# A change to a kernel

A Trainium2 kernel in Tile for eight cores. Each change is traced through the code before it is run; then its result is given, and at the end why.

## The inputs

From the reference program:

~~~python
kernel_name = 'mk_macaron_d1_jaxref_r4_98a085'
_drawn_inputs = setup_float32
def setup_float32(seed: int=0):
    np.random.seed(seed)
    _w = jnp.asarray
    def _L0_attn_setup():
        import jax, jax.numpy as jnp
        import numpy as np
        B, T = (4, 512)
        D_MODEL = 256
        N_HEADS = 8
        HEAD_DIM = 64
        KV_LRANK = 64
        def _orthogonalize_per_head(w):
            chunks = w.reshape(N_HEADS, HEAD_DIM, D_MODEL)
            def ns(m):
                A = m @ m.T
                Bm = 1.5 * jnp.eye(HEAD_DIM, dtype=m.dtype) - 0.5 * A
                return Bm @ m
            return jax.vmap(ns)(chunks).reshape(w.shape)
        key = jax.random.key(0)
        ks = jax.random.split(key, 6)
        def lin(k, out_dim, in_dim):
            bound = 1.0 / np.sqrt(in_dim)
            return jax.random.uniform(k, (out_dim, in_dim), jnp.float32, -bound, bound)
        Wq = _orthogonalize_per_head(lin(ks[0], N_HEADS * HEAD_DIM, D_MODEL))
        return {'x': jax.random.normal(ks[1], (B, T, D_MODEL), jnp.float32), 'Wq': Wq, 'Wkv_down': lin(ks[2], KV_LRANK, D_MODEL), 'Wk_up': lin(ks[3], N_HEADS * HEAD_DIM, KV_LRANK), 'Wv_up': lin(ks[4], N_HEADS * HEAD_DIM, KV_LRANK), 'Wo': lin(ks[5], D_MODEL, N_HEADS * HEAD_DIM)}
    _L0_attn_in = _L0_attn_setup()
    def _L0_ffn_setup():
        import jax, jax.numpy as jnp
        import numpy as np
        B, S, H, I, E = (2, 1024, 256, 128, 8)
        key = jax.random.key(0)
        ks = jax.random.split(key, 5)
        scale_h = 1.0 / np.sqrt(H)
        scale_i = 1.0 / np.sqrt(I)
        return {'hidden_states': jax.random.normal(ks[0], (B, S, H), dtype=jnp.float32), 'gate_w': jax.random.normal(ks[1], (E, H), dtype=jnp.float32) * scale_h, 'w_gate': jax.random.normal(ks[2], (E, I, H), dtype=jnp.float32) * scale_h, 'w_up': jax.random.normal(ks[3], (E, I, H), dtype=jnp.float32) * scale_h, 'w_down': jax.random.normal(ks[4], (E, H, I), dtype=jnp.float32) * scale_i}
    _L0_ffn_in = _L0_ffn_setup()
    _d = {'L0_attn_x': _L0_attn_in['x'], 'L0_attn_Wq': _L0_attn_in['Wq'], 'L0_attn_Wkv_down': _L0_attn_in['Wkv_down'], 'L0_attn_Wk_up': _L0_attn_in['Wk_up'], 'L0_attn_Wv_up': _L0_attn_in['Wv_up'], 'L0_attn_Wo': _L0_attn_in['Wo'], 'L0_ffn_gate_w': _L0_ffn_in['gate_w'], 'L0_ffn_w_gate': _L0_ffn_in['w_gate'], 'L0_ffn_w_up': _L0_ffn_in['w_up'], 'L0_ffn_w_down': _L0_ffn_in['w_down']}
    _x0 = _d['L0_attn_x']
    _d['L0_attn_x'] = jax.random.normal(jax.random.fold_in(jax.random.key(0), 1), (4, 1024, 256), dtype=_x0.dtype)
    del _x0
    return _d
def setup_float32(seed=0):
    import zlib
    import numpy as np
    out = dict(_drawn_inputs(seed))
    spreads = {}
    factors = {'L0_attn_Wq': 3.989,
     'L0_attn_Wkv_down': 4.05,
     'L0_attn_Wk_up': 3.821,
     'L0_attn_Wv_up': 3.5,
     'L0_attn_Wo': 3.448}
    for name, (base, spread) in spreads.items():
        noise = np.random.default_rng([zlib.crc32(name.encode()), seed]).standard_normal(out[name].shape)
        drawn = base * np.exp(spread * noise) if base else spread * noise
        out[name] = jnp.asarray(drawn.astype(out[name].dtype))
    for name, factor in factors.items():
        out[name] = (out[name] * factor).astype(out[name].dtype)
    return out
def setup_inputs():
    return {k: jnp.asarray(v).astype(jnp.bfloat16) for k, v in setup_float32(0).items()}
~~~

## The kernel

This version passes the check below.

~~~python
import contextlib
import concourse.bass as bass
import concourse.tile as tile
from concourse import mybir
from concourse.libnrt import PhysicalAddress, get_dma_mask_from_physical, logical_to_physical_core_id
from concourse.masks import make_identity
F32 = mybir.dt.float32
BF = mybir.dt.bfloat16
HF = mybir.dt.float16
ALU = mybir.AluOpType
ACT = mybir.ActivationFunctionType
AX = mybir.AxisListType
ENG = mybir.EngineType
T = 4
D = 256
E = 8
SHIFT = 60.0
def _core(arm, rank):
    logical = arm.logical - arm.logical % 8 + rank
    phys = logical_to_physical_core_id(logical, arm.node_id_4)
    pa = PhysicalAddress.from_phys(phys, node_id=arm.node_id_4)
    return pa, get_dma_mask_from_physical(arm.pa.phys, phys)
def kernel(tc, ins, outs):
    nc = tc.nc
    v, s, g, pe = nc.vector, nc.scalar, nc.gpsimd, nc.tensor
    out = outs[0]
    x_d = ins["L0_attn_x"][:, :, :].flatten_outer_dims()
    with contextlib.ExitStack() as st:
        const = st.enter_context(tc.tile_pool(name="const", bufs=1))
        work = st.enter_context(tc.tile_pool(name="work", bufs=2))
        ps = st.enter_context(tc.tile_pool(name="ps", bufs=2, space=bass.MemoryType.PSUM))
        def bank(tag, name, shape, dt=F32):
            return ps.tile(list(shape), dt, name=name, tag=tag, bufs={"S": 3, "gut": 2}.get(tag, 1))
        x_sb = const.tile([128, T, D], BF, name="x_sb")
        x_v = x_d.rearrange("(p t) d -> p t d", t=T)
        wg_sb = const.tile([128, E, D], BF, name="wg_sb")
        wu_sb = const.tile([128, E, D], BF, name="wu_sb")
        gw_sb = const.tile([8, D], BF, name="gw_sb")
        wg_v = ins["L0_ffn_w_gate"][:, :, :].rearrange("e i d -> i e d")
        wu_v = ins["L0_ffn_w_up"][:, :, :].rearrange("e i d -> i e d")
        nc.sync.dma_start(out=x_sb[:, 0:2], in_=x_v[:, 0:2])
        nc.scalar.dma_start(out=x_sb[:, 2:4], in_=x_v[:, 2:4])
        nc.sync.dma_start(out=gw_sb[:], in_=ins["L0_ffn_gate_w"][:, :])
        nc.scalar.dma_start(out=wu_sb[:, 0:4], in_=wu_v[:, 0:4])
        nc.sync.dma_start(out=wg_sb[:, 0:4], in_=wg_v[:, 0:4])
        nc.scalar.dma_start(out=wu_sb[:, 4:8], in_=wu_v[:, 4:8])
        nc.sync.dma_start(out=wg_sb[:, 4:8], in_=wg_v[:, 4:8])
        wd_sb = const.tile([128, E, 2, 128], BF, name="wd_sb")
        nc.sync.dma_start(out=wd_sb[:], in_=ins["L0_ffn_w_down"][:, :, :].rearrange("e (h a) i -> h e a i", a=2))
        wkv_sb = const.tile([64, D], BF, name="wkv_sb")
        nc.sync.dma_start(out=wkv_sb[:], in_=ins["L0_attn_Wkv_down"][:, :])
        wq_sb = const.tile([128, 4, D], BF, name="wq_sb")
        nc.sync.dma_start(out=wq_sb[:], in_=ins["L0_attn_Wq"][:, :].rearrange("(j o) d -> o j d", o=128))
        warm = const.tile([128, 512], HF, name="warm")
        v.memset(warm[:], 1.0)
        idh = const.tile([128, 128], HF, name="idh")
        idb = const.tile([128, 128], BF, name="idb")
        make_identity(nc, idh[:])
        make_identity(nc, idb[:])
        mhalf = const.tile([128, T], F32, name="mhalf")
        g.memset(mhalf[:], -0.5)
        em8 = const.tile([128, E], F32, name="em8")
        g.iota(em8[:], pattern=[[1, E]], base=-E, channel_multiplier=0, allow_small_or_imprecise_dtypes=True)
        ones_h = warm[:, 0:128]
        bias_c = const.tile([128, 1], F32, name="bias_c")
        g.memset(bias_c[:], -SHIFT)
        wk_bd = const.tile([128, 4, 128], BF, name="wk_bd")
        wv_bd = const.tile([128, 4, 128], BF, name="wv_bd")
        g.memset(wk_bd[:], 0.0)
        g.memset(wv_bd[:], 0.0)
        for w_bd, nm in ((wk_bd, "L0_attn_Wk_up"), (wv_bd, "L0_attn_Wv_up")):
            src = ins[nm][:, :].rearrange("(j two o) r -> two o j r", two=2, o=64)
            for a in range(2):
                nc.sync.dma_start(out=w_bd[a * 64:(a + 1) * 64, :, a * 64:(a + 1) * 64], in_=src[a])
        wo_sb = const.tile([128, 2, 512], BF, name="wo_sb")
        nc.sync.dma_start(out=wo_sb[:], in_=ins["L0_attn_Wo"][:, :].rearrange("(a m) o -> m a o", a=2))
        CW = 256 + 2 * 66
        mine = const.tile([128, 2, CW], HF, name="mine")
        peer = const.tile([128, 2, CW], HF, name="peer")
        def latT(kv, kt):
            return kv[:, kt // 2, (kt % 2) * 128:(kt % 2 + 1) * 128]
        def ltok(kv, kt):
            o = 256 + (kt % 2) * 66
            return kv[:, kt // 2, o:o + 65]
        def ltoks(c):
            return mine[:, c, 256:].rearrange("p (t r) -> p t r", t=2)
        for c in range(2):
            g.memset(ltoks(c)[:, :, 64:66], 1.0)
        gath = const.tile([128, 8, T, D], BF, name="gath")
        osb = const.tile([128, T, D], BF, name="osb")
        cctx = tc.collective(replica_groups=[list(range(8))], shared_outs=[peer[:], gath[:]], sems=5)
        cc = st.enter_context(cctx)
        s.preload_act_table(ACT.Silu)
        pw = bank("S", "pw", [128, 512])
        for _ in range(9):
            pe.matmul(pw[:], lhsT=ones_h, rhs=warm[:], start=True, stop=True)
        def layernorm(src, n, nm, tag="misc", ev=None):
            stats = work.tile([128, n, 6], F32, name="stats" + nm)
            mv = work.tile([128, n, 2], F32, name="mv" + nm)
            vpe = work.tile([128, n], F32, name="vpe" + nm)
            rstd = work.tile([128, n], F32, name="rstd" + nm)
            xn = work.tile([128, n, D], HF, name="xn" + nm)
            for t in range(n):
                v.bn_stats(stats[:, t, :], src(t))
            for t in range(n):
                v.bn_aggr(mv[:, t, :], stats[:, t, :])
            v.tensor_scalar_add(vpe[:], mv[:, :, 1], 1e-5)
            g.tensor_tensor(out=rstd[:], in0=vpe[:], in1=mhalf[:, :n], op=ALU.pow)
            for t in range(n):
                v.tensor_scalar(out=xn[:, t, :], in0=src(t), scalar1=mv[:, t, 0:1], scalar2=rstd[:, t:t + 1],
                                op0=ALU.subtract, op1=ALU.mult)
            pt = bank(tag, "pt_x", [128, 2, n, 128], HF)
            for t in range(n):
                for c in range(2):
                    last = pe.transpose(pt[:, c, t, :], xn[:, t, c * 128:(c + 1) * 128], idh[:])
            xnT = work.tile([128, 2, n, 128], HF, name="xnT" + nm)
            (ev or v.tensor_copy)(xnT[:], pt[:])
            return xn, xnT, last
        def route(xn, xnT, n, nm, tag="misc", out=None):
            pl = bank(tag, "pl", [128, n, E])
            for t in range(n):
                for c in range(2):
                    pe.matmul(pl[:, t, :], lhsT=xnT[:, c, t, :], rhs=gwT[:, c, :], start=(c == 0), stop=(c == 1))
            mx = work.tile([128, n], F32, name="mx" + nm)
            v.tensor_reduce(out=mx[:], in_=pl[:], axis=AX.X, op=ALU.max)
            th = work.tile([128, n], F32, name="th" + nm)
            with tc.high_priority():
                s.activation(th[:], mx[:], ACT.Tanh, scale=0.5)
            eq = work.tile([128, n, E], F32, name="eq" + nm)
            v.tensor_tensor(out=eq[:], in0=pl[:], in1=mx[:].unsqueeze(2).to_broadcast([128, n, E]), op=ALU.is_equal)
            v.tensor_tensor(out=eq[:], in0=eq[:], in1=em8[:].unsqueeze(1).to_broadcast([128, n, E]), op=ALU.mult)
            rw = work.tile([128, n], F32, name="rw" + nm)
            v.tensor_scalar(out=rw[:], in0=th[:], scalar1=0.5, scalar2=0.5, op0=ALU.mult, op1=ALU.add)
            drw = work.tile([128, n, 128], HF, name="drw" + nm)
            for t in range(n):
                v.tensor_scalar_mul(drw[:, t, :], idh[:], rw[:, t:t + 1])
            px = bank(tag, "px", [128, 2, n, 128])
            for c in range(2):
                for t in range(n):
                    pe.matmul(px[:, c, t, :], lhsT=xn[:, t, c * 128:(c + 1) * 128], rhs=drw[:, t, :], start=True, stop=True)
            xsT = out[0] if out else work.tile([128, 2, n * 128], HF, name="xsT" + nm)
            v.tensor_copy(xsT if out else xsT[:], px[:].rearrange("p c t q -> p c (t q)"))
            sel = work.tile([128, n], F32, name="sel" + nm)
            v.tensor_reduce(out=sel[:], in_=eq[:], axis=AX.X, op=ALU.min)
            dsel = work.tile([128, n, 128], HF, name="dsel" + nm)
            for t in range(n):
                v.tensor_scalar_mul(dsel[:, t, :], idh[:], sel[:, t:t + 1])
            psel = bank(tag, "psel", [128, n * 128])
            pe.matmul(psel[:], lhsT=ones_h, rhs=dsel[:].rearrange("p t q -> p (t q)"), start=True, stop=True)
            selb = out[1] if out else work.tile([128, n * 128], BF, name="selb" + nm)
            with tc.high_priority():
                s.copy(selb if out else selb[:], psel[:])
            return xsT, selb
        def gate_up(pg, pu, e, xsT):
            for w, p in ((wgT, pg), (wuT, pu)):
                for c in range(2):
                    pe.matmul(p, lhsT=w[:, c, e, :], rhs=xsT[:, c, :], start=(c == 0), stop=(c == 1))
        class Experts:
            def __init__(self, xsT, selb, n, m, nm, tag, mul, silu=False):
                self.xsT, self.selb, self.n, self.m, self.nm, self.tag, self.mul, self.silu = xsT, selb, n, m, nm, tag, mul, silu
                self.steps = E // m
                self.h = {}
            def act(self, i):
                n, m, q, nm = self.n, self.m, self.n * 128, self.nm
                gu = bank(self.tag, "gu", [128, 2, m * q])
                for k in range(m):
                    gate_up(gu[:, 0, k * q:(k + 1) * q], gu[:, 1, k * q:(k + 1) * q], i * m + k, self.xsT)
                th = work.tile([128, m * q], BF, name="th" + nm)
                with tc.high_priority():
                    self.last = s.activation(th[:], gu[:, 0, :], ACT.Silu if self.silu else ACT.Tanh,
                                             scale=1.0 if self.silu else 0.5)
                um = work.tile([128, m, q], BF, name="um" + nm)
                for k in range(m):
                    v.scalar_tensor_tensor(out=um[:, k, :], in0=self.selb, scalar=float(i * m + k - E),
                                           in1=gu[:, 1, k * q:(k + 1) * q], op0=ALU.is_equal, op1=ALU.mult)
                ga = th
                if not self.silu:
                    ga = work.tile([128, m * q], BF, name="ga" + nm)
                    v.scalar_tensor_tensor(out=ga[:], in0=th[:], scalar=1.0, in1=gu[:, 0, :], op0=ALU.add, op1=ALU.mult)
                self.h[i] = h = work.tile([128, m * q], BF, name="h" + nm, bufs=3)
                eng = self.mul[i] if isinstance(self.mul, (list, tuple)) else self.mul
                eng.tensor_tensor(out=h[:], in0=um[:].rearrange("p i q -> p (i q)"), in1=ga[:], op=ALU.mult)
            def down(self, i):
                n, m, q = self.n, self.m, self.n * 128
                if i == 0:
                    self.py = bank("py", "py", [128, n, D])
                for k in range(m):
                    for t in range(n):
                        pe.matmul(self.py[:, t, :], lhsT=self.h[i][:, k * q + t * 128:k * q + (t + 1) * 128],
                                  rhs=wdT[:, i * m + k].rearrange("p a m -> p (a m)"),
                                  start=(i == 0 and k == 0 and t == 0), stop=(i == self.steps - 1 and k == m - 1),
                                  skip_group_check=True)
            def run(self, lo=0, hi=None):
                for i in range(lo, self.steps if hi is None else hi):
                    self.act(i)
                    if i:
                        self.down(i - 1)
                if hi is None:
                    self.down(self.steps - 1)
        def ffn_out(py, dst, src, n, k=0.25):
            for t in range(n):
                v.scalar_tensor_tensor(out=dst(t).rearrange("p (m a) -> p a m", a=2),
                                       in0=py[:, t, :].rearrange("p (a m) -> p a m", a=2), scalar=k,
                                       in1=src(t).rearrange("p (m a) -> p a m", a=2), op0=ALU.mult, op1=ALU.add)
        def tiles(buf, t0):
            return lambda t: buf[:, t0 + t, :]
        gwT = const.tile([128, 2, E], BF, name="gwT")
        pt = bank("gut", "pt_gw", [128, 2, E], BF)
        for c in range(2):
            pe.transpose(pt[:, c, :], gw_sb[:, c * 128:(c + 1) * 128], idb[:8, :8])
        s.copy(gwT[:], pt[:])
        wgT = const.tile([128, 2, E, 128], BF, name="wgT")
        wuT = const.tile([128, 2, E, 128], BF, name="wuT")
        wdT = const.tile([128, E, 2, 128], BF, name="wdT")
        def gu_weights(half):
            for dst, srct in ((wuT, wu_sb), (wgT, wg_sb)):
                pt = bank("S", "pt_w", [128, 2, 4, 128], BF)
                for e in range(4):
                    for c in range(2):
                        pe.transpose(pt[:, c, e, :], srct[:, 4 * half + e, c * 128:(c + 1) * 128], idb[:])
                for c in range(2):
                    s.copy(dst[:, c, 4 * half:4 * half + 4, :], pt[:, c])
        def d_weights(half):
            pt = bank("pc", "pt_wd", [128, 4, 2, 128], BF)
            for e in range(4):
                for a in range(2):
                    pe.transpose(pt[:, e, a, :], wd_sb[:, half * 4 + e, a, :], idb[:])
            (s.copy, v.tensor_copy)[half](wdT[:, half * 4:half * 4 + 4], pt[:])
        r1 = []
        xn, xnT, last_t = layernorm(tiles(x_sb, 0), 2, "a")
        r1.append(route(xn, xnT, 2, "a"))
        with tc.issue_after(last_t.ins):
            gu_weights(0)
        xn, xnT, _ = layernorm(tiles(x_sb, 2), 2, "a", "gut")
        r1.append(route(xn, xnT, 2, "a", "gut"))
        with tc.issue_after(last_t.ins):
            gu_weights(1)
            d_weights(0)
            d_weights(1)
        x1 = const.tile([128, T, D], F32, name="x1")
        qbd = const.tile([128, T, 4, 2, 128], HF, name="qbd")
        def project(c):
            ev = (s.copy, v.tensor_copy)[c]
            hn, hT, _ = layernorm(tiles(x1, 2 * c), 2, "a", "misc", ev)
            hTf = hT[:].rearrange("p c t q -> p c (t q)")
            pk = bank("gut", "pk", [128, 256])
            for cc2 in range(2):
                pe.matmul(pk[:], lhsT=wkvT[:, cc2].rearrange("p a r -> p (a r)"), rhs=hTf[:, cc2, :],
                          start=(cc2 == 0), stop=(cc2 == 1))
            ev(mine[:, c, 0:256], pk[:])
            pkt = bank("gut", "pkt", [128, 2, 64])
            for t in range(2):
                for cc2 in range(2):
                    pe.matmul(pkt[:, t, :], lhsT=hT[:, cc2, t, :], rhs=wkvT[:, cc2, 0, :], start=(cc2 == 0), stop=(cc2 == 1))
            ev(ltoks(c)[:, :, 0:64], pkt[:])
            for jj in range(2):
                pq = bank("gut", "pq", [128, 2, 2, 128])
                for i in range(2):
                    for cc2 in range(2):
                        pe.matmul(pq[:, i].rearrange("p t q -> p (t q)"), lhsT=m_sb[:, cc2, 2 * jj + i, :], rhs=hTf[:, cc2, :],
                                  start=(cc2 == 0), stop=(cc2 == 1))
                for a in range(2):
                    (s.copy, v.tensor_copy)[a](
                        qbd[a * 64:(a + 1) * 64, 2 * c:2 * c + 2, 2 * jj:2 * jj + 2, a, :].rearrange("p t i q -> p i t q"),
                        pq[a * 64:(a + 1) * 64])
        for a in range(2):
            v.memset(qbd[(1 - a) * 64:(2 - a) * 64, :, :, a, :], 0.0)
        wkvT = const.tile([128, 2, 2, 64], HF, name="wkvT")
        m_sb = const.tile([128, 2, 4, 128], HF, name="m_sb")
        fa = Experts(r1[0][0], r1[0][1][:], 2, 1, "e1", "S", g, True)
        fb = Experts(r1[1][0], r1[1][1][:], 2, 1, "e1", "S", (g,) * 6 + (v, v), True)
        fa.run()
        ffn_out(fa.py, tiles(x1, 0), tiles(x_sb, 0), 2, 0.5)
        pt = bank("gut", "pt_kv", [128, 2, 64], BF)
        for c in range(2):
            pe.transpose(pt[:, c, :], wkv_sb[:, c * 128:(c + 1) * 128], idb[:64, :64])
        for a in range(2):
            s.copy(wkvT[:, :, a, :], pt[:])
        for c in range(2):
            pm = bank("gut", "pm", [128, 4, 128])
            for j in range(4):
                pe.matmul(pm[:, j, :], lhsT=wq_sb[:, j, c * 128:(c + 1) * 128], rhs=wk_bd[:, j, :], start=True, stop=True)
            s.mul(m_sb[:, c], pm[:], 0.125)
        project(0)
        fb.run(0, 6)
        def send(i, c):
            for arm in tc.SwitchCoreId([ENG.Pool]):
                pa, mask = _core(arm, (arm.logical % 8) ^ 1)
                cc.remote_dma(peer[:, c], mine[:, c], remote_sem=cc.sems[i], pid=pa.pnc, routing_id=pa.rid,
                              dma_engine_mask=mask)
        ctxn = const.tile([128, T, 4, 128], HF, name="ctxn")
        recs = const.tile([128, T, 2, 2, 2], F32, name="recs")
        x2 = const.tile([128, T, D], F32, name="x2")
        class Group:
            def __init__(self, t, kv, combos):
                self.t, self.kv, self.combos = t, kv, combos
                sc = bank("S", "sc", [128, 2, 256])
                for i, (j, kt) in enumerate(combos):
                    pe.matmul(sc[:, i, :], lhsT=latT(kv, kt), rhs=qbd[:, t, j].rearrange("p a q -> p (a q)"),
                              start=True, stop=True)
                self.p = work.tile([128, 2, 2, 128], BF, name="p_sb", bufs=24)
                s.activation(self.p[:].rearrange("p i a q -> p i (a q)"), sc[:], ACT.Exp, bias=-SHIFT)
        def reduce(t, jp, groups):
            pc = bank("pc", "pc", [128, 2, 2, 65])
            for n, gr in enumerate(groups):
                for i, (j, kt) in enumerate(gr.combos):
                    for a in range(2):
                        pe.matmul(pc[:, j % 2, a, :], lhsT=gr.p[:, i, a, :], rhs=ltok(gr.kv, kt),
                                  start=(n == 0 and i == 0 and a == 0), stop=(n == len(groups) - 1), skip_group_check=True)
            rec = recs[:, t, jp]
            v.reciprocal(rec, pc[:, :, :, 64])
            v.tensor_tensor(out=ctxn[:, t, 2 * jp:2 * jp + 2, :].rearrange("p j (a r) -> p j a r", a=2),
                            in0=pc[:, :, :, 0:64], in1=rec.unsqueeze(3).to_broadcast([128, 2, 2, 64]), op=ALU.mult)
        def quarter(t, kv, jp, c):
            return [Group(t, kv, [(j, 2 * c), (j, 2 * c + 1)]) for j in (2 * jp, 2 * jp + 1)]
        send(0, 0)
        fb.run(6)
        with tc.issue_after(fb.last.ins):
            s.preload_act_table(ACT.Exp)
        ffn_out(fb.py, tiles(x1, 2), tiles(x_sb, 2), 2, 0.5)
        project(1)
        cc.wait_inc(cc.sems[0], 16, acquire=[peer[:, 0]])
        early = {}
        for kv in (mine, peer):
            for t in range(2):
                for jp in range(2):
                    early.setdefault((t, jp), []).extend(quarter(t, kv, jp, 0))
        send(1, 1)
        cc.wait_inc(cc.sems[1], 16, acquire=[peer[:, 1]])
        woT = const.tile([128, 4, 256], BF, name="woT")
        pt = bank("gut", "pt_wo", [128, 4, 256], BF)
        for j in range(4):
            for a in range(2):
                pe.transpose(pt[:, j, a * 128:(a + 1) * 128], wo_sb[:, a, j * 128:(j + 1) * 128], idb[:])
        v.tensor_copy(woT[:], pt[:])
        w2 = const.tile([128, 4, 256], HF, name="w2")
        for k in range(2):
            pm = bank("gut", "pw2", [128, 2, 256])
            for jj in range(2):
                j = 2 * k + jj
                pe.matmul(pm[:, jj, :], lhsT=wv_bd[:, j, :], rhs=woT[:, j, :], start=True, stop=True)
            v.tensor_copy(w2[:, 2 * k:2 * k + 2], pm[:])
        for t in range(2):
            for kv in (mine, peer):
                for jp in range(2):
                    early[t, jp].extend(quarter(t, kv, jp, 1))
            for jp in range(2):
                reduce(t, jp, early[t, jp])
        for t in range(2, T):
            for jp in range(2):
                reduce(t, jp, [gr for c in range(2) for kv in (mine, peer) for gr in quarter(t, kv, jp, c)])
        def at2(buf, t):
            sl = buf[:, t:t + 1] if isinstance(t, int) else buf[:, bass.ds(t, 1)]
            return sl.rearrange("p o d -> p (o d)") if len(buf.shape) == 3 else sl.rearrange("p o j r -> p (o j r)")
        def out_proj(t):
            ct = at2(ctxn, t)
            pt = bank("misc", "pt_c", [128, 4, 128], HF)
            for j in range(4):
                pe.transpose(pt[:, j, :], ct[:, j * 128:(j + 1) * 128], idh[:])
            ctT = work.tile([128, 4, 128], HF, name="ctT")
            v.tensor_copy(ctT[:], pt[:])
            po = bank("misc", "po", [128, 256])
            for j in range(4):
                pe.matmul(po[:], lhsT=ctT[:, j, :], rhs=w2[:, j, :], start=(j == 0), stop=(j == 3))
            v.tensor_tensor(out=at2(x2, t), in0=po[:], in1=at2(x1, t), op=ALU.add)
        xs_all = const.tile([128, T, 2, 128], HF, name="xs_all")
        sb_all = const.tile([128, T, 128], BF, name="sb_all")
        def chain(t):
            out_proj(t)
            xn, xnT, _ = layernorm(lambda _: at2(x2, t), 1, "b")
            route(xn, xnT, 1, "b", out=(at2(xs_all, t).rearrange("p (c q) -> p c q", c=2), at2(sb_all, t)))
        def ffn2(t, tag, silu=False, mul=g):
            f2 = Experts(at2(xs_all, t).rearrange("p (c q) -> p c q", c=2), at2(sb_all, t), 1, 2, "e2" + tag, tag, mul, silu)
            f2.t = t
            return f2
        def fin2(f2):
            ffn_out(f2.py, lambda _: at2(osb, f2.t), lambda _: at2(x2, f2.t), 1, 0.5 if f2.silu else 0.25)
        for t in range(T):
            with tc.high_priority():
                chain(t)
        ok = work.tile([128, T * 8], F32, name="ok")
        rf = recs[:].rearrange("p t i j a -> p (t i j a)")
        v.tensor_scalar(out=ok[:], in0=rf, scalar1=2.0 ** -100, scalar2=None, op0=ALU.is_ge)
        v.scalar_tensor_tensor(out=ok[:], in0=rf, scalar=2.0 ** 100, in1=ok[:], op0=ALU.is_le, op1=ALU.mult)
        okm = work.tile([128, 1], HF, name="okm")
        v.tensor_reduce(out=okm[:], in_=ok[:], axis=AX.X, op=ALU.min)
        pf = bank("py", "pf", [1, 1])
        pe.matmul(pf[:], lhsT=okm[:], rhs=ones_h[:, 0:1], start=True, stop=True)
        flag = const.tile([1, 1], mybir.dt.int32, name="flag")
        v.tensor_copy(flag[:], pf[:])
        for t in range(2):
            f2 = ffn2(t, "gut")
            f2.run()
            fin2(f2)
        def exact():
            qf = qbd[:].rearrange("p t j a q -> p (t j) a q")
            cf = ctxn[:].rearrange("p t j r -> p (t j) r")
            with tc.For_i(0, T) as t:
                with tc.For_i(0, 4) as j:
                    i = t * 4 + j
                    for a in range(2):
                        sp = []
                        mxs = work.tile([128, 2], F32, name="mxs")
                        for h, kv in enumerate((mine, peer)):
                            sq = bank("S", "sq", [128, 2, 256])
                            for c in range(2):
                                pe.matmul(sq[:, c, :], lhsT=qf[:, bass.ds(i, 1), a, :].rearrange("p o q -> p (o q)"),
                                          rhs=kv[:, c, 0:256], start=True, stop=True)
                            v.tensor_reduce(out=mxs[:, h:h + 1], in_=sq[:].rearrange("p c k -> p (c k)"), axis=AX.X, op=ALU.max)
                            sp.append(sq)
                        nm = work.tile([128, 1], F32, name="nmx")
                        v.tensor_reduce(out=nm[:], in_=mxs[:], axis=AX.X, op=ALU.max, negate=True)
                        pt = bank("gut", "pt_p", [128, 8, 128], BF)
                        for h in range(2):
                            pq = work.tile([128, 512], BF, name="pq_sb")
                            s.activation(pq[:], sp[h][:].rearrange("p c k -> p (c k)"), ACT.Exp, bias=nm[:])
                            for k in range(4):
                                pe.transpose(pt[:, 4 * h + k, :], pq[:, k * 128:(k + 1) * 128], idb[:])
                        pT = work.tile([128, 8, 128], BF, name="pT_sb")
                        v.tensor_copy(pT[:], pt[:])
                        po = bank("pc", "pcx", [128, 65])
                        for k in range(8):
                            pe.matmul(po[:], lhsT=pT[:, k, :], rhs=ltok((mine, peer)[k // 4], k % 4), start=(k == 0), stop=(k == 7))
                        rc = work.tile([128, 1], F32, name="rcx")
                        v.reciprocal(rc[:], po[:, 64:65])
                        v.tensor_scalar(out=cf[:, bass.ds(i, 1), a * 64:(a + 1) * 64].rearrange("p o r -> p (o r)"),
                                        in0=po[:, 0:64], scalar1=rc[:], scalar2=None, op0=ALU.mult)
                chain(t)
                f2 = ffn2(t, "gut")
                f2.run()
                fin2(f2)
        count = nc.values_load(flag[0:1, 0:1], min_val=0, max_val=128)
        with tc.If(count < 128):
            exact()
        of = out[:, :, :].flatten_outer_dims().rearrange("(r p t) d -> r p t d", r=8, t=T)
        def gather(i, lo, hi):
            for arm in tc.SwitchCoreId([ENG.Pool, ENG.SP]):
                r = arm.logical % 8
                if r == 0:
                    nc.sync.dma_start(out=of[0][:, lo:hi], in_=osb[:, lo:hi])
                    n = sum(get_dma_mask_from_physical(_core(arm, q)[0].phys, arm.pa.phys).bit_count() for q in range(1, 8))
                    cc.wait_inc(cc.sems[2 + i], n, acquire=[gath[:, :, lo:hi]])
                    for q in range(1, 8, 2):
                        q2 = min(q + 2, 8)
                        nc.sync.dma_start(out=of[q:q2, :, lo:hi].rearrange("r p t d -> p r t d"), in_=gath[:, q:q2, lo:hi])
                else:
                    pa, mask = _core(arm, 0)
                    cc.remote_dma(gath[:, r, lo:hi], osb[:, lo:hi], remote_sem=cc.sems[2 + i], pid=pa.pnc,
                                  routing_id=pa.rid, dma_engine_mask=mask)
        s.preload_act_table(ACT.Silu)
        gather(0, 0, 2)
        f2 = ffn2(2, "S", True)
        f2.run()
        fin2(f2)
        f3 = ffn2(3, "gut", True, (g, g, v, v))
        f3.run(0, 2)
        gather(1, 2, 3)
        f3.run(2)
        fin2(f3)
        gather(2, 3, 4)
def input_shard_spec():
    return {"L0_attn_x": (("core_a", "core_b"), "hbm", None)}
~~~

## The check

Each version is built for the chip and then run in the instruction-level simulator with its race detector on. The run must end, and the outputs must be finite and agree with the reference within bounds. A version can fail by a data race, a semaphore race, a deadlock, NaN or inf, wrong values, a read of memory that it has not written, or a refusal by the build. The simulator fills memory that was never written with NaN and refuses most reads of bytes that still belong to an earlier tile. Tile gives a tile its slot at its first write; tiles of one tag take their slots in the order in which the code first writes them, while other ready work may be reordered; a deadlock over slots is found when the kernel is built.

## Change 1, to the kernel above

~~~diff
--- before.py
+++ after.py
@@ -267,8 +267,8 @@
             v.memset(qbd[(1 - a) * 64:(2 - a) * 64, :, :, a, :], 0.0)
         wkvT = const.tile([128, 2, 2, 64], HF, name="wkvT")
         m_sb = const.tile([128, 2, 4, 128], HF, name="m_sb")
-        fa = Experts(r1[0][0], r1[0][1][:], 2, 1, "e1", "S", g, True)
-        fb = Experts(r1[1][0], r1[1][1][:], 2, 1, "e1", "S", (g,) * 6 + (v, v), True)
+        fa = Experts(r1[0][0], r1[0][1][:], 2, 1, "e1", "S", v, True)
+        fb = Experts(r1[1][0], r1[1][1][:], 2, 1, "e1", "S", (v, v, g, g, v, v, v, v), True)
         fa.run()
         ffn_out(fa.py, tiles(x1, 0), tiles(x_sb, 0), 2, 0.5)
         pt = bank("gut", "pt_kv", [128, 2, 64], BF)
@@ -389,9 +389,12 @@
         flag = const.tile([1, 1], mybir.dt.int32, name="flag")
         v.tensor_copy(flag[:], pf[:])
         for t in range(2):
-            f2 = ffn2(t, "gut")
+            f2 = ffn2(t, "gut", False, (g, v)[t])
             f2.run()
             fin2(f2)
+        f2 = ffn2(2, "S", False, v)
+        f2.run()
+        fin2(f2)
         def exact():
             qf = qbd[:].rearrange("p t j a q -> p (t j) a q")
             cf = ctxn[:].rearrange("p t j r -> p (t j) r")
@@ -447,16 +450,10 @@
                     pa, mask = _core(arm, 0)
                     cc.remote_dma(gath[:, r, lo:hi], osb[:, lo:hi], remote_sem=cc.sems[2 + i], pid=pa.pnc,
                                   routing_id=pa.rid, dma_engine_mask=mask)
-        s.preload_act_table(ACT.Silu)
-        gather(0, 0, 2)
-        f2 = ffn2(2, "S", True)
-        f2.run()
-        fin2(f2)
-        f3 = ffn2(3, "gut", True, (g, g, v, v))
-        f3.run(0, 2)
-        gather(1, 2, 3)
-        f3.run(2)
+        gather(0, 0, 3)
+        f3 = ffn2(3, "S", False, v)
+        f3.run()
         fin2(f3)
-        gather(2, 3, 4)
+        gather(1, 3, 4)
 def input_shard_spec():
     return {"L0_attn_x": (("core_a", "core_b"), "hbm", None)}
~~~

### Trace

1. The diff, hunk by hunk.
 - Hunk 1: the final product `h = um * ga` of `fa` moves from `g` to `v`. For `fb` the per-step tuple becomes `(v, v, g, g, v, v, v, v)`. Work tags `ume1`, `the1`, `he1` and PSUM tag `S` are touched.
 - Hunk 2: `ffn2(t, "gut", False, (g, v)[t])` for t = 0, 1. A new block before `exact` computes token tile 2 with tag `S`, tanh form, engine `v`, and writes `osb[:, 2]`.
 - Hunk 3: the Silu preload is removed. Three gathers (0:2, 2:3, 3:4) become two (0:3, 3:4) on `cc.sems[2]` and `cc.sems[3]`. Tile 3 changes from `gut`/Silu to `S`/tanh on `v`.

2. Hunk 1, operands. With n=2, m=1, q=256, `um` is [128,1,256] BF, viewed as [128,256]; `ga = th` is [128,256] BF; `h` is the same. All three are SBUF tiles starting at partition 0. Does VectorE accept them? It takes two SBUF tensor inputs, and the Trainium skill's hang condition for two vector inputs needs different start quadrants, which is not so here. The op is legal.

3. Hunk 1, indexing. `self.steps = E // m` is 8, and the tuple has 8 entries. `fb.run(0, 6)` uses v, v, g, g, v, v; `fb.run(6)` does act(6) and act(7) on v, then down(7). No index passes the end. `fa.mul` is one engine, so the `isinstance` test takes the other branch.

4. Hunk 1, slots. `he1` has 3 buffers: act(3) of `fa` needs the release of `h[0]`, read by down(0). The run order is act(0), act(1), down(0), act(2), down(1), act(3), so down(0) precedes act(3). For `fb`, act(0) reuses a slot of an `fa` product whose down precedes it in code. The engine choice adds no dependency other than queue order, and dependencies all point backwards in code order. No cycle arises.

5. Hunk 2, tiles 0 and 1. With n=1, m=2, steps are 4; `(g, v)[t]` gives g, then v. `the2gut`, `ume2gut`, `gae2gut`, `he2gut` keep their shapes. Tile 1's `h` reuses tile 0's slots across engines; these are tracked tiles, so the wait is generated. Closed.

6. Hunk 2, tile 2 operands. `ffn2(2, "S", False, v)` reads `xs_all[:, 2]` and `sb_all[:, 2]`. Who writes them? `for t in range(T): ... chain(t)` ran for t = 0..3 earlier, and `route(..., out=...)` fills both. `fin2` reads `x2[:, 2]`, written by `out_proj(2)`. Every byte has an earlier writer.
 PSUM: `gu` is [128, 2, 256] F32 = 2048 B, one bank. Two groups (k=0,1) for gate and two for up share that bank, each complete before the next opens, on disjoint columns. A later `first_mm` clears bits, not data, per the Trainium skill's PSUM page, so the finished sums stay. In `py`, only i=0, k=0, t=0 starts; one column range accumulates over 4 × 2 matmuls. Sound.

7. Hunk 2, space. The only new tag is `gae2S`: 256 × 2 B × 2 buffers = 1 KiB per partition. The large items (`gath` 16 KiB, `p_sb` 24 KiB, `qbd` 8 KiB, weights of about 4 KiB each) leave a wide margin below 208 KiB. PSUM stays S 3 + gut 2 + misc, pc, py 1 each = 8 banks.

8. Hunk 2, slot deadlock. Can tile 2 run ahead on `S` and block tile 1? Up to three products can fill `he2S`; the fourth waits for tile 2's down(0). That needs `py`, which follows tile 1's `py`, released by `fin2` of tile 1. Besides that `py`, tile 1 takes slots of `gut`, `the2gut`, `ume2gut`, `gae2gut` and `he2gut` only, so it needs nothing from tile 2. The `S` order is all `Group` score tiles, then these four `gu` tiles; the scores drain through Exp into `p_sb`, whose reduces do not need `gu`. `pf` takes `py` before tile 0 and is released by `v.tensor_copy(flag[:], pf[:])`. The chain ends.

9. Hunk 2 with the conditional. If `count < 128`, does tile 2's early result survive wrongly? `exact` loops `For_i(0, T)`, reruns `chain(t)` and rewrites `osb` at `bass.ds(t, 1)` for all four tiles, tile 2 included. The early write of `osb[:, 2]` comes first in code, and its overlap with the dynamic write is tracked. The early reads of `xs_all`, `sb_all`, `x2` likewise precede the rewrites. The `sq` tiles inside reuse `S` slots of `gu` tiles whose readers are traced before the block. Fresh values hold on both paths.

10. Hunk 3, arithmetic. Silu is g·0.5·(1+tanh(g/2)). In tanh form the kernel computes `(th + 1) * gu`, twice Silu, and `fin2` uses `0.5 if f2.silu else 0.25`. With `silu=False` the factor is 0.25, so the scale agrees. Does the BF rounding of `th` hurt? An error of about 2^-9 near ±1 times |g| is small next to bf16 outputs. It applies to one addend beside the residual `x2`.

11. Hunk 3, activation table. The removed preload served the Silu activations of tiles 2 and 3. Are any left after it? Both are now Tanh, and the last preload is Exp. The Trainium skill lists tanh in the set anchored by exp, and says a compiler pass places a load where needed. The removal costs no correctness.

12. Hunk 3, first gather. On ranks 1..7, `cc.remote_dma(gath[:, r, 0:3], osb[:, 0:3], remote_sem=cc.sems[2])` reads columns 0, 1, 2: tiles 0, 1 by hunk 2's loop, tile 2 by its new block, or all by `exact`. All writers precede it. On rank 0, `n` sums the mask bit counts of q = 1..7, one transfer each; the mask does not depend on lo:hi, so the count stays right for the larger payload. The wait acquires `gath[:, :, 0:3]`, the range then read.

13. Hunk 3, output. `range(1, 8, 2)` gives (1,3), (3,5), (5,7), (7,8): every rank 1..7 once. With lo:hi 0:3, both sides are [128, 2 or 1, 3, 256], with 768 contiguous elements per rank. Rank 0 sends its own `osb[:, 0:3]`. The second gather covers 3:4, so 0:3 and 3:4 cover T=4 with no overlap.

14. Hunk 3, semaphores. Could increments of the second gather satisfy the first wait? The first uses `sems[2 + 0]`, the second `sems[2 + 1]`; attention uses 0 and 1. Each index gets one round. `sems[4]` has no increment and no wait, so nothing hangs on it. No printed line requires it to be used.

15. Hunk 3, tile 3. `ffn2(3, "S", False, v)` reuses tile 2's tags; `f3.run()` runs four acts and downs in the usual order, then `fin2` writes `osb[:, 3]`. The first gather may still be reading `osb[:, 0:3]`, disjoint bytes. `gather(1, 3, 4)` follows `fin2` and depends on its write. `gath[:, r, 3:4]` is disjoint from the range rank 0 may still be reading. No race.

16. Weighing. No step left a fault. The riskiest new access is the read of `osb[:, 2]` in the widened first gather after a conditional that may rewrite it. It closes by the new `fin2(f2)` ahead of `exact`, and by `exact` rewriting every t. Remaining doubt lies with unseen scheduling of the added `S` tiles ahead of the conditional. The forecast is a pass.

Verdict before the run: it passes the check (chance of passing: 90 in 100).

### Result

The version passed the check.

## Why change 1 passed

A near version read memory that it had not written, or went out of bounds:

~~~text
concourse.bass_interp.WorkerFailure: Worker process crashed during simulation: 1 (exit code 1), 2 (exit code 1), 3 (exit code 1), 4 (exit code 1), 5 (exit code 1), 6 (exit code 1), 7 (exit code 1), 8 (exit code 1)
Worker 1 raised RuntimeError: Attempt to read data for sbuf tensor he2S_3033 (id: 343) accessed memory that's potentially conflicting with
- he2S_2726 (line 180, id: 289)
(The other workers' errors are in this exception's `raised`, and on stderr.)
~~~

From that version to this one:

~~~diff
--- before.py
+++ after.py
@@ -393,6 +393,7 @@
             f2.run()
             fin2(f2)
-        f2b = ffn2(2, "S", False, v)
-        f2b.run(0, 2)
+        f2 = ffn2(2, "S", False, v)
+        f2.run()
+        fin2(f2)
         def exact():
             qf = qbd[:].rearrange("p t j a q -> p (t j) a q")
@@ -435,5 +436,4 @@
         with tc.If(count < 128):
             exact()
-            f2b.run(0, 2)
         of = out[:, :, :].flatten_outer_dims().rearrange("(r p t) d -> r p t d", r=8, t=T)
         def gather(i, lo, hi):
@@ -451,13 +451,9 @@
                     cc.remote_dma(gath[:, r, lo:hi], osb[:, lo:hi], remote_sem=cc.sems[2 + i], pid=pa.pnc,
                                   routing_id=pa.rid, dma_engine_mask=mask)
-        gather(0, 0, 2)
-        f2b.run(2)
-        fin2(f2b)
-        f3 = ffn2(3, "gut", False, v)
-        f3.run(0, 2)
-        gather(1, 2, 3)
-        f3.run(2)
+        gather(0, 0, 3)
+        f3 = ffn2(3, "S", False, v)
+        f3.run()
         fin2(f3)
-        gather(2, 3, 4)
+        gather(1, 3, 4)
 def input_shard_spec():
     return {"L0_attn_x": (("core_a", "core_b"), "hbm", None)}
~~~

The easiest place to break is the `tc.If(count < 128)` that now falls between tile 2's expert work and its gather. In the near version `f2b.run(0, 2)` stood before it and again inside it. Tracing the arm's call rebinds `self.h[0]`, `self.h[1]` and `self.py`, so the later `f2b.run(2)`, whose `down(1)` reads `self.h[1]`, names a tile whose only write is inside the arm. With the arm not taken, that write never happens, and the slot (`he2S` has 3) still holds a product made before the `If`. The message shows this: data of `he2S_3033` was to be read where `he2S_2726` lies. By the code the first is the arm's `h[1]`, the only `he2S` tile written in the arm and read after the join; the second is likely the first `h[0]`, since the message does not name the instructions.

Here `f2.run()` and `fin2(f2)` finish before `exact`. No `work` or `ps` tile written in the arm is read after the join: `exact` builds its own local `f2`, finishes it, and `f3` is built afterwards. What crosses are `const` buffers such as `osb`, `x2`, `xs_all` and `sb_all`, written before the branch (`osb` for tiles 0 to 2 only; `fin2(f3)` writes tile 3 after it) and rewritten for every `t` inside it. `gather(0, 0, 3)` therefore reads written bytes on either path. The deciding rule, that an untaken arm writes nothing, comes from the code; the check and message show the refused read. In the original kernel `chain(2)` came before the `If`, and the expert work and output of tile 2 outside the arm came wholly after it.

On a chip. No chip run of this version is shown, and a pass in the simulator leaves that open.

The trace in hindsight. The forecast was right. Step 9 decided it, with step 16: tile 2 is finished before `exact`, which rewrites `osb` for all four tiles. Step 9 covered the `const` buffers and the `S` slots, but did not ask whether a `work` or `ps` tile written in the arm is read after the join, which is the risk the near version shows. The recounts hold: 8 PSUM banks, 2048 B for `gu`, 1 KiB for `gae2S`, 768 elements per rank. The pass settles in the simulator the open doubt of step 16 about scheduling the added `S` tiles. Steps 4, 5 and 9 rested on Tile's tracking of dependencies.

To carry over. When work held in an object such as `Experts` moves across a `tc.If`, check which tile each attribute names after the arm has been traced, and that no tile written only in the arm is read after the join.
